# Slot reuse and pacing of the Pool gathers: the per-group slot semaphores give way to progress counters, and every PSUM part is signalled on one semaphore

A Trainium2 kernel in raw Bass, reviewed for correctness before it was run.

## The reference

~~~python
import numpy as np
import jax
import jax.numpy as jnp
def _softmax(x, axis=-1):
    return jax.nn.softmax(x, axis=axis)
def _gelu(x):
    return jax.nn.gelu(x, approximate=True)
def _silu(x):
    return jax.nn.silu(x)
def _sigmoid(x):
    return jax.nn.sigmoid(x)
def _layernorm(x, axis=-1, eps=1e-05):
    m = jnp.mean(x, axis=axis, keepdims=True)
    v = jnp.var(x, axis=axis, keepdims=True)
    return (x - m) / jnp.sqrt(v + eps)
def _scatter_add(tgt, idx, src, axis=0):
    return tgt.at[idx].add(src)
def _segment_sum(src, seg, n):
    return jax.ops.segment_sum(src, seg, n)
kernel_name = 'mk_gnn_resnorm_d2_gnn_r32_e14e48'
def setup_inputs(seed: int=0):
    np.random.seed(seed)
    _w = jnp.asarray
    def _rec_inputs():
        import jax
        import jax.numpy as jnp
        _gk = jax.random.key(seed)
        x = -0.0005121 + 1.001 * jax.random.normal(jax.random.fold_in(_gk, 1), (3125, 64), jnp.float32)
        src = jax.random.randint(jax.random.fold_in(_gk, 2), (100000,), 0, 3125, jnp.int32)
        dst = jnp.minimum((3125 * jax.random.uniform(jax.random.fold_in(_gk, 3), (100000,)) ** 2.0).astype(jnp.int32), 99999)
        _o = jnp.argsort(dst, stable=True)
        src = src[_o]
        dst = dst[_o]
        edge_attr_3 = 0.000669165 + 0.999965 * jax.random.normal(jax.random.fold_in(_gk, 11), (100000, 3), jnp.float32)
        edge_weight1 = jax.random.uniform(jax.random.fold_in(_gk, 13), (100000, 1), jnp.float32, 0.0, 9.99999)
        return (x, src, dst, edge_attr_3, edge_weight1)
    x, src, dst, edge_attr_3, edge_weight1 = _rec_inputs()
    def _L0_gnn_setup():
        import jax, jax.numpy as jnp
        import numpy as np
        N, E, L, HEADS, HID = (50000, 18750, 4, 8, 128)
        IN_C, OUT_C = (64, 64)
        D_HEAD = HID // HEADS
        def _layer_norm(x, g, b, eps=1e-05):
            m = jnp.mean(x, axis=-1, keepdims=True)
            v = jnp.mean((x - m) ** 2, axis=-1, keepdims=True)
            return (x - m) * jax.lax.rsqrt(v + eps) * g + b
        def _transformer_conv(h, src, dst, Wq, bq, Wk, bk, Wv, bv, Ws, bs, Wbeta):
            n, f = h.shape
            q = (h @ Wq.T + bq)[dst].reshape(-1, HEADS, D_HEAD)
            k = (h @ Wk.T + bk)[src].reshape(-1, HEADS, D_HEAD)
            v = (h @ Wv.T + bv)[src].reshape(-1, HEADS, D_HEAD)
            alpha = jnp.sum(q * k, axis=-1) / float(np.sqrt(D_HEAD))
            amax = jax.ops.segment_max(alpha, dst, num_segments=n)
            ex = jnp.exp(alpha - amax[dst])
            denom = jax.ops.segment_sum(ex, dst, num_segments=n)
            a = ex / (denom[dst] + 1e-16)
            out = jax.ops.segment_sum((a[:, :, None] * v).reshape(-1, f), dst, num_segments=n)
            x_r = h @ Ws.T + bs
            beta = jax.nn.sigmoid(jnp.concatenate([out, x_r, out - x_r], axis=-1) @ Wbeta.T)
            return beta * x_r + (1.0 - beta) * out
        def _forward(x, src, dst, Wi, bi, Wq, bq, Wk, bk, Wv, bv, Ws, bs, Wbeta, ln_g, ln_b, W1, b1, W2, b2, Wo, bo):
            h = jax.nn.gelu(x @ Wi.T + bi, approximate=False)
            for i in range(L):
                res = h
                h = _transformer_conv(h, src, dst, Wq[i], bq[i], Wk[i], bk[i], Wv[i], bv[i], Ws[i], bs[i], Wbeta[i])
                h = _layer_norm(h + res, ln_g[i], ln_b[i])
                res = h
                f = jax.nn.gelu(h @ W1[i].T + b1[i], approximate=False) @ W2[i].T + b2[i]
                h = f + res
            return h @ Wo.T + bo
        key = jax.random.key(seed)
        ks = jax.random.split(key, 24)
        rn = lambda k, shp, s=0.05: jax.random.normal(k, shp, jnp.float32) * s
        x = jax.random.normal(ks[0], (N, IN_C), jnp.float32)
        edge_index = jax.random.randint(ks[1], (2, E), 0, N, dtype=jnp.int64)
        return {'x': x, 'edge_index': edge_index, 'Wi': rn(ks[2], (HID, IN_C)), 'bi': jnp.zeros((HID,), jnp.float32), 'Wq': rn(ks[3], (L, HID, HID)), 'bq': jnp.zeros((L, HID), jnp.float32), 'Wk': rn(ks[4], (L, HID, HID)), 'bk': jnp.zeros((L, HID), jnp.float32), 'Wv': rn(ks[5], (L, HID, HID)), 'bv': jnp.zeros((L, HID), jnp.float32), 'Ws': rn(ks[6], (L, HID, HID)), 'bs': jnp.zeros((L, HID), jnp.float32), 'Wbeta': rn(ks[7], (L, 1, 3 * HID)), 'ln_g': jnp.ones((L, HID), jnp.float32), 'ln_b': jnp.zeros((L, HID), jnp.float32), 'W1': rn(ks[8], (L, 4 * HID, HID)), 'b1': jnp.zeros((L, 4 * HID), jnp.float32), 'W2': rn(ks[9], (L, HID, 4 * HID)), 'b2': jnp.zeros((L, HID), jnp.float32), 'Wo': rn(ks[10], (OUT_C, HID)), 'bo': jnp.zeros((OUT_C,), jnp.float32)}
    _L0_gnn_all = _L0_gnn_setup()
    _L0_gnn_in = {k: v for k, v in _L0_gnn_all.items() if k in ('Wi', 'bi', 'Wq', 'bq', 'Wk', 'bk', 'Wv', 'bv', 'Ws', 'bs', 'Wbeta', 'ln_g', 'ln_b', 'W1', 'b1', 'W2', 'b2', 'Wo', 'bo')}
    del _L0_gnn_all
    def _L1_gnn_setup():
        import jax, jax.numpy as jnp
        import numpy as np
        N, E, DIN, DOUT, NB = (50000, 25000, 64, 64, 16)
        MAX_RADIUS = 10.0
        key = jax.random.key(seed)
        ks = jax.random.split(key, 16)
        x = jax.random.normal(ks[0], (N, DIN), dtype=jnp.float32)
        edge_index = jax.random.randint(ks[1], (2, E), 0, N, dtype=jnp.int64)
        edge_vec = jax.random.normal(ks[2], (E, 3), dtype=jnp.float32)
        edge_len = jax.random.uniform(ks[3], (E, 1), dtype=jnp.float32) * MAX_RADIUS
        def lin(k, fan_in, fan_out):
            b = 1.0 / np.sqrt(fan_in)
            kw, kb = jax.random.split(k)
            W = jax.random.uniform(kw, (fan_in, fan_out), minval=-b, maxval=b, dtype=jnp.float32)
            bias = jax.random.uniform(kb, (fan_out,), minval=-b, maxval=b, dtype=jnp.float32)
            return (W, bias)
        mw1, mb1 = lin(ks[4], 2 * DIN + NB, 2 * DOUT)
        mw2, mb2 = lin(ks[5], 2 * DOUT, DOUT)
        uw1, ub1 = lin(ks[6], DIN + DOUT, DOUT)
        uw2, ub2 = lin(ks[7], DOUT, DOUT)
        ln_g = jnp.ones((DOUT,), dtype=jnp.float32)
        ln_b = jnp.zeros((DOUT,), dtype=jnp.float32)
        return {'x': x, 'edge_index': edge_index, 'edge_vec': edge_vec, 'edge_len': edge_len, 'mw1': mw1, 'mb1': mb1, 'mw2': mw2, 'mb2': mb2, 'uw1': uw1, 'ub1': ub1, 'uw2': uw2, 'ub2': ub2, 'ln_g': ln_g, 'ln_b': ln_b}
    _L1_gnn_all = _L1_gnn_setup()
    _L1_gnn_in = {k: v for k, v in _L1_gnn_all.items() if k in ('mw1', 'mb1', 'mw2', 'mb2', 'uw1', 'ub1', 'uw2', 'ub2', 'ln_g', 'ln_b')}
    del _L1_gnn_all
    return {'x': x, 'src': src, 'dst': dst, 'edge_attr_3': edge_attr_3, 'edge_weight1': edge_weight1, 'L0_gnn_Wi': _L0_gnn_in['Wi'], 'L0_gnn_bi': _L0_gnn_in['bi'], 'L0_gnn_Wq': _L0_gnn_in['Wq'], 'L0_gnn_bq': _L0_gnn_in['bq'], 'L0_gnn_Wk': _L0_gnn_in['Wk'], 'L0_gnn_bk': _L0_gnn_in['bk'], 'L0_gnn_Wv': _L0_gnn_in['Wv'], 'L0_gnn_bv': _L0_gnn_in['bv'], 'L0_gnn_Ws': _L0_gnn_in['Ws'], 'L0_gnn_bs': _L0_gnn_in['bs'], 'L0_gnn_Wbeta': _L0_gnn_in['Wbeta'], 'L0_gnn_ln_g': _L0_gnn_in['ln_g'], 'L0_gnn_ln_b': _L0_gnn_in['ln_b'], 'L0_gnn_W1': _L0_gnn_in['W1'], 'L0_gnn_b1': _L0_gnn_in['b1'], 'L0_gnn_W2': _L0_gnn_in['W2'], 'L0_gnn_b2': _L0_gnn_in['b2'], 'L0_gnn_Wo': _L0_gnn_in['Wo'], 'L0_gnn_bo': _L0_gnn_in['bo'], 'L1_gnn_mw1': _L1_gnn_in['mw1'], 'L1_gnn_mb1': _L1_gnn_in['mb1'], 'L1_gnn_mw2': _L1_gnn_in['mw2'], 'L1_gnn_mb2': _L1_gnn_in['mb2'], 'L1_gnn_uw1': _L1_gnn_in['uw1'], 'L1_gnn_ub1': _L1_gnn_in['ub1'], 'L1_gnn_uw2': _L1_gnn_in['uw2'], 'L1_gnn_ub2': _L1_gnn_in['ub2'], 'L1_gnn_ln_g': _L1_gnn_in['ln_g'], 'L1_gnn_ln_b': _L1_gnn_in['ln_b']}
def reference(x, src, dst, edge_attr_3, edge_weight1, L0_gnn_Wi, L0_gnn_bi, L0_gnn_Wq, L0_gnn_bq, L0_gnn_Wk, L0_gnn_bk, L0_gnn_Wv, L0_gnn_bv, L0_gnn_Ws, L0_gnn_bs, L0_gnn_Wbeta, L0_gnn_ln_g, L0_gnn_ln_b, L0_gnn_W1, L0_gnn_b1, L0_gnn_W2, L0_gnn_b2, L0_gnn_Wo, L0_gnn_bo, L1_gnn_mw1, L1_gnn_mb1, L1_gnn_mw2, L1_gnn_mb2, L1_gnn_uw1, L1_gnn_ub1, L1_gnn_uw2, L1_gnn_ub2, L1_gnn_ln_g, L1_gnn_ln_b):
    import jax
    import jax.numpy as jnp
    def _L0_gnn_ref(x, edge_index, Wi, bi, Wq, bq, Wk, bk, Wv, bv, Ws, bs, Wbeta, ln_g, ln_b, W1, b1, W2, b2, Wo, bo):
        import jax, jax.numpy as jnp
        import numpy as np
        N, E, L, HEADS, HID = (50000, 18750, 4, 8, 128)
        IN_C, OUT_C = (64, 64)
        D_HEAD = HID // HEADS
        def _layer_norm(x, g, b, eps=1e-05):
            m = jnp.mean(x, axis=-1, keepdims=True)
            v = jnp.mean((x - m) ** 2, axis=-1, keepdims=True)
            return (x - m) * jax.lax.rsqrt(v + eps) * g + b
        def _transformer_conv(h, src, dst, Wq, bq, Wk, bk, Wv, bv, Ws, bs, Wbeta):
            n, f = h.shape
            q = (h @ Wq.T + bq)[dst].reshape(-1, HEADS, D_HEAD)
            k = (h @ Wk.T + bk)[src].reshape(-1, HEADS, D_HEAD)
            v = (h @ Wv.T + bv)[src].reshape(-1, HEADS, D_HEAD)
            alpha = jnp.sum(q * k, axis=-1) / float(np.sqrt(D_HEAD))
            amax = jax.ops.segment_max(alpha, dst, num_segments=n)
            ex = jnp.exp(alpha - amax[dst])
            denom = jax.ops.segment_sum(ex, dst, num_segments=n)
            a = ex / (denom[dst] + 1e-16)
            out = jax.ops.segment_sum((a[:, :, None] * v).reshape(-1, f), dst, num_segments=n)
            x_r = h @ Ws.T + bs
            beta = jax.nn.sigmoid(jnp.concatenate([out, x_r, out - x_r], axis=-1) @ Wbeta.T)
            return beta * x_r + (1.0 - beta) * out
        def _forward(x, src, dst, Wi, bi, Wq, bq, Wk, bk, Wv, bv, Ws, bs, Wbeta, ln_g, ln_b, W1, b1, W2, b2, Wo, bo):
            h = jax.nn.gelu(x @ Wi.T + bi, approximate=False)
            for i in range(L):
                res = h
                h = _transformer_conv(h, src, dst, Wq[i], bq[i], Wk[i], bk[i], Wv[i], bv[i], Ws[i], bs[i], Wbeta[i])
                h = _layer_norm(h + res, ln_g[i], ln_b[i])
                res = h
                f = jax.nn.gelu(h @ W1[i].T + b1[i], approximate=False) @ W2[i].T + b2[i]
                h = f + res
            return h @ Wo.T + bo
        src, dst = (edge_index[0], edge_index[1])
        return _forward(x, src, dst, Wi, bi, Wq, bq, Wk, bk, Wv, bv, Ws, bs, Wbeta, ln_g, ln_b, W1, b1, W2, b2, Wo, bo)
    def _L1_gnn_ref(x, edge_index, edge_vec, edge_len, mw1, mb1, mw2, mb2, uw1, ub1, uw2, ub2, ln_g, ln_b):
        import jax, jax.numpy as jnp
        import numpy as np
        N, E, DIN, DOUT, NB = (50000, 25000, 64, 64, 16)
        MAX_RADIUS = 10.0
        src, dst = (edge_index[0], edge_index[1])
        dist = edge_len[:, 0]
        centers = jnp.linspace(0.0, MAX_RADIUS, NB)
        width = (centers[1] - centers[0]) * 0.5
        rbf = jnp.exp(-(dist[:, None] - centers) ** 2 / (2.0 * width ** 2))
        msg_in = jnp.concatenate([x[src], x[dst], rbf], axis=-1)
        msg = jax.nn.silu(msg_in @ mw1 + mb1) @ mw2 + mb2
        agg = jax.ops.segment_sum(msg, dst, num_segments=x.shape[0])
        cnt = jax.ops.segment_sum(jnp.ones((dst.shape[0],), dtype=x.dtype), dst, num_segments=x.shape[0])
        agg = agg / jnp.maximum(cnt, 1.0)[:, None]
        upd_in = jnp.concatenate([x, agg], axis=-1)
        out = jax.nn.silu(upd_in @ uw1 + ub1) @ uw2 + ub2
        mu = out.mean(-1, keepdims=True)
        var = ((out - mu) ** 2).mean(-1, keepdims=True)
        out = (out - mu) * jax.lax.rsqrt(var + 1e-05) * ln_g + ln_b
        return out
    edge_index = jnp.stack([src, dst])
    x = _layernorm(x + _L0_gnn_ref(x, edge_index, L0_gnn_Wi, L0_gnn_bi, L0_gnn_Wq, L0_gnn_bq, L0_gnn_Wk, L0_gnn_bk, L0_gnn_Wv, L0_gnn_bv, L0_gnn_Ws, L0_gnn_bs, L0_gnn_Wbeta, L0_gnn_ln_g, L0_gnn_ln_b, L0_gnn_W1, L0_gnn_b1, L0_gnn_W2, L0_gnn_b2, L0_gnn_Wo, L0_gnn_bo), axis=-1)
    x = _layernorm(x + _L1_gnn_ref(x, edge_index, edge_attr_3, edge_weight1, L1_gnn_mw1, L1_gnn_mb1, L1_gnn_mw2, L1_gnn_mb2, L1_gnn_uw1, L1_gnn_ub1, L1_gnn_uw2, L1_gnn_ub2, L1_gnn_ln_g, L1_gnn_ln_b), axis=-1)
    return x
_drawn_inputs = setup_inputs
def setup_inputs(seed=0):
    import zlib
    import numpy as np
    out = dict(_drawn_inputs(seed))
    spreads = {'L0_gnn_bi': (0.0, 0.1),
     'L0_gnn_bq': (0.0, 0.8),
     'L0_gnn_bk': (0.0, 0.8),
     'L0_gnn_bv': (0.0, 0.1),
     'L0_gnn_bs': (0.0, 0.1),
     'L0_gnn_ln_g': (1.0, 0.2),
     'L0_gnn_ln_b': (0.0, 0.1),
     'L0_gnn_b1': (0.0, 0.1),
     'L0_gnn_b2': (0.0, 0.1),
     'L0_gnn_bo': (0.0, 0.1),
     'L1_gnn_ln_g': (1.0, 0.2),
     'L1_gnn_ln_b': (0.0, 0.1)}
    factors = {'edge_weight1': 8.0, 'L0_gnn_Wq': 2.845, 'L0_gnn_Wk': 2.912, 'L1_gnn_mb1': 5.833}
    for name, (base, spread) in spreads.items():
        noise = np.random.default_rng([zlib.crc32(name.encode()), seed]).standard_normal(out[name].shape)
        drawn = base * np.exp(spread * noise) if base else spread * noise
        out[name] = jnp.asarray(drawn.astype(out[name].dtype))
    for name, factor in factors.items():
        out[name] = (out[name] * factor).astype(out[name].dtype)
    return out
~~~

## The kernel before

This version passed the check below.

Parts that the change does not touch are left out, as marked.

~~~python
from contextlib import ExitStack
import numpy as np
import concourse.bass as bass
from concourse import mybir
F32 = mybir.dt.float32
BF16 = mybir.dt.bfloat16
I32 = mybir.dt.int32
ALU = mybir.AluOpType
ACT = mybir.ActivationFunctionType
X = mybir.AxisListType.X
P = 128
N = 3125
E = 100000
L = 4
HEADS, DH = 8, 16
HID = HEADS * DH
NB = -(-N // P)
NPAD = NB * P
TILES = -(-E // P) + 2
PLACES = -(-E // P) + NB - 1
CH = 16
RING = 4
CHUNKS = -(-PLACES // CH)
V = CHUNKS * CH
VC = -(-V // P)
FULL, REM = CHUNKS // RING, CHUNKS % RING
G = 4
NG = CH // G
VW = DH + 1
KVW = HID + HEADS * VW
BW = 5
NI = NB // BW
NT = -(-NB // 4)
GW = BW * P
GA = BW * HEADS * VW
HALF = GW // 2
BIG = 1.0e30
RW = P + 4
SPAN = TILES
HEAD = 512
NEAR = RING
ROUNDS = 4
LAST_PLACES = PLACES - (CHUNKS - 1) * CH
LAST_NG = -(-LAST_PLACES // G)
START = (RING - 1) * NG + 1
NBASIS = 16
STACK = P // NBASIS
QS, BAND = 2 * HID, KVW
VEC0_W = 3 * HID
VEC1 = {"bo": 0, "mb1": 64, "mb2": 192, "ub1": 256, "ub2": 320, "g": 384, "b": 448}
VEC1_W = 512
XW = 65
FIN_W = P + 64 + XW + 1
ASKED = ((0, 0), (1, 0), (0, 1), (2, 0), (1, 1), (3, 0), (2, 1), (3, 1), (4, 0), (4, 1))
PARTS = ((0, 3), (3, 6), (6, 9), (9, 12), (12, 14), (14, 16))
WITHIN = [m for m, (_, end) in enumerate(PARTS) if end % G]
LAST_PARTS = [m for m, (first, _) in enumerate(PARTS) if first < LAST_PLACES]
LAST_HALVES = -(-LAST_PLACES // (CH // 2))
assert PARTS[LAST_PARTS[-1]][1] == LAST_PLACES and len(LAST_PARTS) > 1
assert LAST_HALVES == 1 and LAST_PARTS[0] in WITHIN and LAST_NG > 1
assert NB % BW == 0 and REM > 1 and FULL % ROUNDS == 0
def build_program(nc, a, out):
    with ExitStack() as ctx:
        def sb(name, shape, dt=F32):
            return ctx.enter_context(nc.sbuf_tensor(name, shape, dt))
        def sem(name):
            return ctx.enter_context(nc.semaphore(name))
        def sems(name, n):
            return [sem(f"{name}{k}") for k in range(n)]
        bank = [ctx.enter_context(nc.psum_tensor(f"bank{k}", [P, 512], F32)) for k in range(8)]
        kv_table = nc.dram_tensor("kv_table", [NPAD, KVW], F32, kind="Internal").ap()
        src_table = nc.dram_tensor("src_table", [NPAD, HID], F32, kind="Internal").ap()
        flat_dst = nc.dram_tensor("flat_dst", [VC * P * P + P], F32, kind="Internal").ap()
        flat_rst = nc.dram_tensor("flat_rst", [2, CH, VC * HEADS, RW], BF16, kind="Internal").ap()
        flat_len = nc.dram_tensor("flat_len", [VC * P * P], F32, kind="Internal").ap()
        flat_rel = nc.dram_tensor("flat_rel", [3, VC * P * P], BF16, kind="Internal").ap()
# ... lines 77 to 141 left out
        at = [0]
        def node_tile(width):
            s = at[0]
            at[0] += width
            assert at[0] <= RING * CH * KVW
            return flat_slots[:, s:s + width]
        def rows_of(n, width=P):
            return node_tile(n * width).rearrange("p (b k) -> p b k", b=n)
        tsrc = rows_of(BW)
# ... lines 151 to 216 left out
        sums_ready, deviations_ready, x_sums, x_devs = sem("sums_ready"), sem("deviations_ready"), sem("x_sums"), sem("x_devs")
        x_dev = sb("x_dev", [P, BW])
        x_ps, x_out, src_ps, dst_ps, pair_q, pair_s = sem("x_ps"), sem("x_out"), sem("src_ps"), sem("dst_ps"), sem("pair_q"), sem("pair_s")
        r_ps = sem("r_ps")
        t_in, t_ps, t_out = sem("t_in"), sem("t_ps"), sem("t_out")
        ffn_ps, ffn_act = sem("ffn_ps"), sem("ffn_act")
        composed, composed_kept = sem("composed"), sem("composed_kept")
        mean_ready, mean_ps, mean_out = sem("mean_ready"), sem("mean_ps"), sem("mean_out")
        hid_ps, hid_act, y_ps, y_ev = sem("hid_ps"), sem("hid_act"), sem("y_ps"), sem("y_ev")
        var_ready, var_ans = sem("var_ready"), sem("var_ans")
        h_new, a_ps, a_ev, tab_out, post = sem("h_new"), sem("a_ps"), sem("a_ev"), sem("tab_out"), sem("post")
        act_req, act_ans = sem("act_req"), sem("act_ans")
        node_done, acc_zero = sem("node_done"), sem("acc_zero")
        idx_in = sems("idx_in", RING)
        kv_in = [sems(f"kv_in{k}_", NG) for k in range(RING)]
        slot_free = [sems(f"slot_free{k}_", NG) for k in range(RING)]
        oh_far = sem("oh_far")
        oh_made, sq_spread, ohT_made, q_spread = sem("oh_made"), sem("sq_spread"), sem("ohT_made"), sem("q_spread")
        spread_used, alpha_done, alpha_turned = sem("spread_used"), sem("alpha_done"), sem("alpha_turned")
        rcol_done, fwd_one, bwd_one = sem("rcol_done"), sem("fwd_one"), sem("bwd_one")
        rows_turned, rows_copied, carry_set = sem("rows_turned"), sem("rows_copied"), sem("carry_set")
        carries_packed = sem("carries_packed")
        f_done, b_done, cols_turned, cols_copied = sem("f_done"), sem("b_done"), sem("cols_turned"), sem("cols_copied")
        gap_done, shift_done, shift_spread, scale_done = sem("gap_done"), sem("shift_done"), sem("shift_spread"), sem("scale_done")
        fwd_two, bwd_two, max_done, arg_done = sem("fwd_two"), sem("bwd_two"), sem("max_done"), sem("arg_done")
        ex_done, ex_turned, w_done = sem("ex_done"), sem("ex_turned"), sem("w_done")
        acc_scaled, acc_done, part_ps = sem("acc_scaled"), sem("acc_done"), sem("part_ps")
        len_in, sq_done, rbf_done, ld_basis = sems("len_in", 2), sem("sq_done"), sem("rbf_done"), sem("ld_basis")
        silu_done, one_set = sem("silu_done"), sem("one_set")
        out_ready, out_sent = sem("out_ready"), sem("out_sent")
        counted = [sums_ready, deviations_ready, x_sums, x_devs, in_ps, in_act, s_ps, q_ev, h_ev, f2_ps, wo_ps, wo_ev, x_new, x_ps, x_out, src_ps, dst_ps, r_ps, pair_q, pair_s, a_ev, a_ps, acc_done, part_ps, acc_scaled, acc_zero, act_ans, act_req,
                   alpha_done, alpha_turned, arg_done, b_done, bwd_one, bwd_two, carries_packed,
                   carry_set, cols_copied, cols_turned, ex_done, ex_turned, f_done, ffn_act,
                   ffn_ps, fwd_one, fwd_two, gap_done, h_new, composed, composed_kept, mean_ready,
                   mean_ps, mean_out, hid_ps, hid_act, y_ps, y_ev, var_ready, var_ans,
                   max_done, node_done, ohT_made, oh_far, oh_made, sq_spread, one_set,
                   out_ready, post, q_spread, rbf_done, rcol_done, rows_copied, rows_turned,
                   scale_done, shift_done, shift_spread, silu_done, spread_used, sq_done, t_in,
                   t_out, t_ps, w_done,
                   *[s for ring in slot_free for s in ring]]
        def is_last(i, k):
            return isinstance(i, int) and i == FULL and k == REM - 1
        def groups_of(i, k):
            return LAST_NG if is_last(i, k) else NG
        def counts_for(j, groups):
            return NG - j if j == groups - 1 else 1
        def turn_of(l, i, k, j=0):
            return l * (FULL + (k < REM - 1 or (k == REM - 1 and j < LAST_NG))) + i
        def after(l, i, k):
            return turn_of(l, i + (k + 1) // RING, (k + 1) % RING)
        def landed(l, i, k, j):
            lost = min(max((j + 1) * G - LAST_PLACES, 0), G) if k == REM - 1 else 0
            short = lost if isinstance(i, int) and i == FULL else 0
            a_pass = G * (FULL + (k < REM)) - lost
            return 16 * a_pass * l + (16 * G * (i + 1) - 16 * short if isinstance(i, int) else 16 * G * i + 16 * G)
# ... lines 272 to 282 left out
        def _(sp):
# ... lines 284 to 294 left out
            def stage_indices(k, l, i):
                c = RING * i + k
                sp.wait_ge(spread_used, START + NG * (l * CHUNKS + c - RING + 1))
                load_indices(k, c)
            def load_indices(k, c):
                load_sources(k, c)
                load_terms(k, c)
            def load_sources(k, c):
                sp.dma_start(idx[:, k, :], src_e[:, bass.ds(c * CH, CH)]).then_inc(idx_in[k], 16)
            def load_terms(k, c):
                sp.dma_start(terms[:, k, :], flat_rel[:, bass.ds(c * CH * P, CH * P)].rearrange("f (j x) -> f j x", j=NG))\
# ... lines 306 to 309 left out
            def load_keys(l):
                sp.dma_start(w_kv[:, :], a["w_kv"][bass.ds(l * P, P), :]).then_inc(ld_kv, 16)
                sp.dma_start(vec_kv[:, :], a["vec_kv"][bass.ds(l, 1), :].to_broadcast([P, KVW])).then_inc(ld_kv, 16)
            def load_layer(l):
                sp.wait_ge(h_new, START + 2 * NI * l)
# ... lines 315 to 318 left out
            def store_table(l):
                for i in range(NI):
                    sp.wait_ge(a_ev, START + NB * l + BW * (i + 1))
                    sp.dma_start(kv_table[i * GW:(i + 1) * GW, :].rearrange("(b p) k -> p b k", p=P),
                                 kvst[:, i * BW:(i + 1) * BW, :]).then_inc(tab_out, 16)
            def stage_first(l):
                sp.wait_ge(spread_used, START + NG * CHUNKS * l)
                for k in range(RING):
                    load_indices(k, k)
# ... lines 328 to 348 left out
            for first, neighbour in ((0, r_prev), (2, r_next)):
                sp.dma_start(neighbour, flat_dst[first:first + VC * P * P].rearrange("(c p e) -> p c e", p=P, e=P)).then_inc(su_prev, 16)
            sp.wait_ge(su_terms, 1)
            for f in range(3):
                sp.dma_start(flat_rel[f, :].rearrange("(c p e) -> p c e", p=P, e=P), r_terms[:, f, :, :]).then_inc(su_termsd, 16)
            sp.wait_ge(su_termsd, 48)
            for k in range(RING):
                load_terms(k, k)
            sp.wait_ge(su_rst, 1)
            for i in range(2):
                for m in range(HEADS):
                    sp.dma_start(flat_rst[i].rearrange("t (c m) e -> m t c e", m=HEADS)[m], r_bf[m * CH:(m + 1) * CH, i, :, :])\
                        .then_inc(su_rstd, 16)
            sp.wait_ge(su_rstd, 16 * 2 * HEADS)
            for first, end, landed_all in ((0, NEAR, su_tabs), (NEAR, CHUNKS, su_far)):
                for i in range(2):
                    sp.dma_start(resets[:, i, first:end, :].rearrange("p c e -> p (c e)"),
                                 flat_rst[i][:, first:end, :].rearrange("t c e -> t (c e)").unsqueeze(0)
                                 .to_broadcast([HEADS, CH, (end - first) * RW])).then_inc(landed_all, 16)
            sp.wait_ge(su_far, 32)
            with sp.Fori(0, L - 1) as l:
# ... lines 370 to 372 left out
                load_keys(l + 1)
                sp.wait_ge(q_ev, START + NB * (l + 1))
                load_queries(l + 1)
                store_table(l + 1)
# ... lines 377 to 382 left out
            for i in range(NI):
                sp.wait_ge(pair_s, START + 2 * (i + 1))
                sp.wait_ge(dst_ps, START + i + 1)
                sp.dma_start(src_table[i * GW:(i + 1) * GW, :].rearrange("(b p) k -> p b k", p=P),
                             kvst[:, i * BW:(i + 1) * BW, 0:HID]).then_inc(tab_out, 16)
            with sp.Fori(1, FULL) as i:
                for k in range(RING):
# ... lines 390 to 394 left out
                sp.dma_start(out[i * GW:(i + 1) * GW, :].rearrange("(b p) k -> p b k", p=P), out_rows[i]).then_inc(out_sent, 16)
            sp.wait_ge(out_ready, START + NI)
            full = (N // P) % BW
            lo = (NI - 1) * BW * P
            sp.dma_start(out[lo:lo + full * P, :].rearrange("(b p) k -> p b k", p=P), out_rows[NI - 1][:, 0:full, :]).then_inc(out_sent, 16)
            sp.dma_start(out[lo + full * P:N, :], out_rows[NI - 1][0:N - lo - full * P, full, :]).then_inc(out_sent, 16)
            sp.wait_ge(out_sent, 16 * (NI + 1))
        @block.gpsimd
        def _(pool):
            for s in counted:
                pool.sem_inc(s, START)
            pool.wait_ge(su_idx, 1)
            for c in range(VC):
                pool.indirect_dma_start(row_sets[:, c, :], None, a["edge_t"],
                                        bass.IndirectOffsetOnAxis(ap=vti[:, c:c + 1], axis=0)).then_inc(su_rows, 16)
            uses = [[pool.alloc_register(f"uses{k}_{j}") for j in range(NG)] for k in range(RING)]
            for k in range(RING):
                for j in range(NG):
                    pool.reg_mov(uses[k][j], 0)
            def gather_chunk(k, turn, l, table, width, places=CH):
                groups = -(-places // G)
                used = [pool.snap(uses[k][j]) for j in range(groups)]
                if k == 2:
                    pool.wait_ge(su_termsd, 48)
                if k == 3:
                    pool.wait_ge(su_rstd, 16 * 2 * HEADS)
                pool.wait_ge(tab_out, 16 * NI * (l + 1))
                pool.wait_ge(idx_in[k], 16 * (turn + 1))
                for j in range(groups):
                    if isinstance(turn, int):
                        pool.wait_ge(slot_free[k][j], START + turn)
                    else:
                        pool.wait_ge(slot_free[k][j], START + used[j])
                        pool.reg_add(uses[k][j], uses[k][j], 1)
                    for t in range(j * G, min((j + 1) * G, places)):
                        pool.indirect_dma_start(slots[:, k, t, 0:width], None, table,
                                                bass.IndirectOffsetOnAxis(ap=idx[:, k, t:t + 1], axis=0))\
                            .then_inc(kv_in[k][j], 16)
            def gather_rest(l, table, width):
                for k in range(REM):
                    gather_chunk(k, turn_of(l, FULL, k), l, table, width, min(CH, PLACES - (RING * FULL + k) * CH))
            with pool.Fori(0, L) as l:
                with pool.Fori(0, FULL) as i:
                    for k in range(RING):
                        gather_chunk(k, turn_of(l, i, k), l, kv_table, KVW)
                gather_rest(l, kv_table, KVW)
            with pool.Fori(0, FULL) as i:
                for k in range(RING):
                    gather_chunk(k, turn_of(L, i, k), L, src_table, HID)
            gather_rest(L, src_table, HID)
            def root(sums, out, nth):
                pool.wait_ge(var_ans, START + 2 * nth)
                pool.tensor_tensor(guarded[:, :], sums, eps[:, :], ALU.add).then_inc(var_ans, 1)
                pool.wait_ge(var_ans, START + 2 * nth + 1)
                pool.tensor_tensor(out, guarded[:, :], half_power[:, :], ALU.pow).then_inc(var_ans, 1)
            for nth, (i, m) in enumerate(ASKED):
                pool.wait_ge(var_ready, START + nth + 1)
                root(var_of[2 * i + m], inv_of[2 * i + m], nth)
        @block.scalar
        def _(act):
            def turned_onehots(g, j, groups=NG):
                act.wait_ge(sq_spread, START + NG * g + j + 1)
                act.wait_ge(q_spread, START + NG * g + max(j - 1, 0))
                act.activation(ohT[:, j % 2, :, :].rearrange("p a b -> p (a b)"), bank[j % 2][:, :], ACT.Relu,
                               bias=miss[:, 0:1], scale=-1.0).then_inc(ohT_made, counts_for(j, groups))
            def onehots(l, g, k, prior, halves):
                act.wait_ge(acc_done, START + CH * (l * CHUNKS + prior))
                for half in range(halves):
                    skipped = 2 - halves if half == halves - 1 else 0
                    for t in range(half * CH // 2, (half + 1) * CH // 2):
                        act.activation(oh[:, k % 2, t, :], iota[:, :], ACT.Abs, bias=rel_e[:, bass.ds((prior + 1) * CH + t, 1)],
                                       scale=-1.0).then_inc(oh_far, 1 + (skipped * CH // 2 if t == (half + 1) * CH // 2 - 1 else 0))
                    tiles = oh[:, k % 2, half * CH // 2:(half + 1) * CH // 2, :]
                    act.wait_ge(oh_far, START + CH * (l * (CHUNKS - 1) + prior) + (half + 1) * CH // 2)
# ... lines 469 to 523 left out
            def silu(g, k, j, groups):
                act.wait_ge(spread_used, START + NG * g + j + 1)
                s = slots[:, k, j * G:(j + 1) * G, HID:2 * HID]
                act.activation(s, s, ACT.Silu).then_inc(silu_done, counts_for(j, groups))
            def deviation(out, width, sums=st[5]):
                return act.activation(out[:, :], sums[:, :], ACT.Sqrt, bias=eps[:, 0:1], scale=1.0 / width)
            def start_rows():
# ... lines 531 to 550 left out
            def normed(l, i):
                r = NI * l + i
                act.wait_ge(h_new, START + 2 * NI * l + 2 * max(i - 1, 0))
                act.wait_ge(t_ps, START + r + 1)
                act.activation(zT[i % 2][:, 0:4 * P], bank[0][:, :], ACT.Identity, bias=cols[:, 5:6],
                               scale=cols[:, 4:5]).then_inc(t_out, 1)
                act.activation(zT[i % 2][:, 4 * P:GW], bank[1][:, 0:P], ACT.Identity, bias=cols[:, 5:6],
                               scale=cols[:, 4:5]).then_inc(t_out, 1)
            def feed(l, i):
                for k in range(8):
# ... lines 561 to 638 left out
        def _(pe):
            def spread_terms(g, turn, k, j, groups=NG):
                pe.wait_ge(terms_in[k], 16 * (turn + 1))
                pe.wait_ge(ohT_made, START + NG * g + max(j - 1, 0))
                pe.matmul(bank[j % 2][:, :], spread[:, j, :], terms[:, k, :], start=True, stop=True)\
                    .then_inc(sq_spread, counts_for(j, groups))
            def rows(g, k, j, blocks, basis=None, groups=NG):
                pe.wait_ge(ohT_made, START + NG * g + j + 1)
                pe.wait_ge(spread_used, START + NG * g + max(j - 1, 0))
                for t in range(G):
                    o = bank[2 + j % 2][:, t * P:(t + 1) * P]
                    mm = pe.matmul(o, ohT[:, j % 2, t, :], qs[:, blocks[j * G + t], 0:HID],
                                   start=True, stop=basis is None)
                    if basis is not None:
                        q, half = (j * G + t) // (CH // STACK), (j * G + t) % (CH // STACK)
                        mm = pe.matmul(o, rbf[:, k % 2, half, :], m_1c[:, q, :],
                                       start=False, stop=True)
                mm.then_inc(q_spread, counts_for(j, groups))
            def add_up(g, k, j, width, done, base, last=False):
                pe.wait_ge(done, START + NG * base + j + 1)
                pe.wait_ge(oh_made, START + 2 * g + j // 2 + 1)
                parts = LAST_PARTS if last else range(len(PARTS))
                for t in range(j * G, min((j + 1) * G, PARTS[parts[-1]][1])):
                    part = next(m for m in parts if PARTS[m][0] <= t < PARTS[m][1])
                    first, end = PARTS[part]
                    if t == first:
                        pe.wait_ge(acc_done, START + CH * g + (PARTS[part - 2][1] if part > 1 else PARTS[part - 2][1] - CH))
                    o = (t - first) * HEADS * VW
                    mm = pe.matmul(bank[6 + part % 2][:, o:o + width], oh[:, k % 2, t, :], slots[:, k, t, HID:HID + width],
                                   start=True, stop=True)
                    if t % G == G - 1 or (last and t == LAST_PLACES - 1):
                        mm.then_inc(slot_free[k][j], 1)
                    elif t == end - 1:
                        mm.then_inc(part_ps, len(WITHIN) if last else 1)
            def block_numbers(c):
                return loaded(c, mybir.EngineType.PE)
            def turn_alpha(g):
                pe.wait_ge(alpha_done, START + NG * g + NG)
                pe.wait_ge(w_done, START + NG * g)
                pe.transpose(bank[4][:, 0:P], alpha[:, :, :].rearrange("p h t -> p (h t)"), ident[:, :])\
                    .then_inc(alpha_turned, 1)
            def turn_ends(g):
                pe.wait_ge(fwd_one, START + g + 1)
                pe.wait_ge(bwd_one, START + g + 1)
                pe.wait_ge(scale_done, START + g)
                for m, col in enumerate((fwd[:, P - 1:P], rcol[:, 0:1], bwd[:, 0:1], rcol[:, 1:2])):
                    mm = pe.transpose(bank[5][0:1, m * P:(m + 1) * P], col, ident[:, :])
                mm.then_inc(rows_turned, 1)
            def attend_step(l, i, k, ahead):
                c = RING * i + k
# ... lines 689 to 691 left out
                if ahead:
                    blocks = block_numbers(c + 1)
                    spread_terms(n, turn_n, kn, 0, groups)
                pe.wait_ge(carries_packed, START + g + 1)
                pe.wait_ge(rows_copied, START + 2 * g + 2)
                pe.matmul(bank[5][:, 0:1], c_row[:, 0, :], ones[0:1, 0:1], start=True, stop=True)
# ... lines 698 to 726 left out
                add_up(g, k, 3, HEADS * VW, w_done, g)
            def front(g, turn, k, blocks, basis=None):
                spread_terms(g, turn, k, 0)
                spread_terms(g, turn, k, 1)
# ... lines 731 to 777 left out
            def queries(l):
                pe.wait_ge(ld_q, 32 * (l + 1))
                pe.wait_ge(a_ev, START + NB * (l + 1))
                for b in range(NB):
                    pe.wait_ge(q_ev, START + NB * l + max(b - 1, 0))
                    rows_b = hT[b // BW][:, b % BW * P:(b % BW + 1) * P]
                    pe.matmul(bank[6 + b % 2][:, 0:QS], rows_b, w_qs[:, :], start=True, stop=True).then_inc(s_ps, 1)
# ... lines 785 to 788 left out
                    if b % 4 == 3 or b == NB - 1:
                        mm.then_inc(r_ps, 1)
            def turn_rows(l, i, last):
                r = NI * l + i
                pe.wait_ge(t_in, START + r + 1)
                pe.wait_ge(t_out, START + 2 * r)
                if last and i > 2:
                    pe.wait_ge(pair_s, START + 2 * (i - 2))
# ... lines 797 to 882 left out
            LAST = L - 1
# ... lines 884 to 915 left out
            def turn_means(i):
                pe.wait_ge(mean_ready, START + i + 1)
                pe.wait_ge(mean_out, START + 2 * i)
                for b in range(BW):
                    mm = pe.transpose(bank[b // 4][:, b % 4 * P:(b % 4 + 1) * P], mean[i][:, b, :], ident[:, :])
                mm.then_inc(mean_ps, 1)
            def span(i, part):
                return slice(i * GW + 4 * P, (i + 1) * GW) if part else slice(i * GW, i * GW + 4 * P)
            def hidden_ps(i, part):
                return bank[2 + part + i % 2 * 4][0:64, 0:(BW - 4) * P if part else 4 * P]
            def hide_x(i):
# ... lines 927 to 929 left out
            def hide_mean(i):
                pe.wait_ge(mean_out, START + 2 * i + 2)
                for part in range(2):
                    mm = pe.matmul(hidden_ps(i, part), m_2u, meanT[i][:, span(0, part)], start=False, stop=True)
                mm.then_inc(hid_ps, 1)
            def emit(i):
                pe.wait_ge(hid_act, START + 2 * i + 2)
                pe.wait_ge(y_ev, START + max(i - 1, 0))
                for b in range(BW):
                    mm = pe.matmul(bank[5 - i % 2][:, b * 64:(b + 1) * 64], hidden[i][:, b * P:(b + 1) * P], u_2[:, :],
                                   start=True, stop=True)
                mm.then_inc(y_ps, 1)
            pe.wait_ge(composed_kept, START + 1)
            hide_x(0)
# ... lines 944 to 952 left out
        def _(dve):
# ... lines 954 to 1010 left out
                                                  op0=ALU.is_le, op1=ALU.mult, accum_out=vt[:, k, c:c + 1]))
            step(dve.tensor_tensor(vt[:, 2, :], vt[:, 1, :], place[:, :], ALU.add))
            step(dve.tensor_scalar(vt[:, 2, :], vt[:, 2, :], float(TILES - 1), None, ALU.min))
            step(dve.tensor_scalar(vt[:, 3, :], vt[:, 0, :], float(NB - 1), None, ALU.min))
            dve.tensor_copy(vti[:, :], vt[:, 2, :]).then_inc(su_idx, 1)
            step(dve.tensor_scalar(vt[:, 1, :], vt[:, 0, :], float(P), None, ALU.mult))
            def onehots(g, k, c, half, halves=2):
                H = CH // 2
                dve.tensor_tensor(oh[:, k % 2, half * H:(half + 1) * H, :], bc(count[:, :], H),
                                  bcl(rel_e[:, bass.ds(c * CH + half * H, H)], P), ALU.is_equal)\
                    .then_inc(oh_made, 2 - half if half == halves - 1 else 1)
            def add_place(g, l, i, k, t, blocks, width):
                part = next(m for m in range(len(PARTS)) if PARTS[m][0] <= t < PARTS[m][1])
                first, end = PARTS[part]
                last = is_last(i, k)
                if t == first and (end % G == 0 or (last and end == LAST_PLACES)):
                    j = (end - 1) // G
                    dve.wait_ge(slot_free[k][j], START + turn_of(l, i, k, j) + 1)
                elif t == first:
                    dve.wait_ge(part_ps, START + len(WITHIN) * g + WITHIN.index(part) + 1)
                dve.wait_ge(acc_done, START + CH * g + t)
                a_t, o = acc[:, blocks[t], 0:width], (t - first) * HEADS * VW
                dve.tensor_tensor(a_t, a_t, bank[6 + part % 2][:, o:o + width], ALU.add)\
                    .then_inc(acc_done, CH - t if last and t == LAST_PLACES - 1 else 1)
            def add_part(g, l, i, k, part, blocks, width):
                for t in range(*PARTS[part]):
                    add_place(g, l, i, k, t, blocks, width)
            def block_numbers(c):
                return loaded(c, mybir.EngineType.DVE)
            def multiply(g, l, i, k, j):
                groups = groups_of(i, k)
                dve.wait_ge(kv_in[k][j], landed(l, i, k, j))
                dve.wait_ge(q_spread, START + NG * g + j + 1)
                keys = slots[:, k, j * G:(j + 1) * G, 0:HID]
                dve.tensor_tensor(keys, keys, bank[2 + j % 2][:, :].rearrange("p (t k) -> p t k", t=G),
                                  ALU.mult).then_inc(spread_used, counts_for(j, groups))
            def sum_heads(g, k, j, groups=NG):
                dve.wait_ge(spread_used, START + NG * g + j + 1)
                dve.tensor_reduce(alpha[:, :, j * G:(j + 1) * G].rearrange("p h t -> p t h"),
                                  slots[:, k, j * G:(j + 1) * G, 0:HID].rearrange("p t (h d) -> p t h d", h=HEADS),
# ... lines 1051 to 1061 left out
            def carries(g, c):
                dve.wait_ge(carry_set, START + g + 1)
                dve.wait_ge(cols_turned, START + g)
                dve.wait_ge(carries_packed, START + g)
                dve.wait_ge(rows_copied, START + 2 * g + 1)
                dve.tensor_tensor_scan(f_out[:, :, :].rearrange("p h t -> p (h t)"),
# ... lines 1068 to 1076 left out
                dve.wait_ge(b_done, START + g + 1)
                dve.tensor_copy(c_row[:, :, :].rearrange("p a (h t) -> p a h t", h=HEADS), c_out).then_inc(carries_packed, 1)
                dve.tensor_tensor(gap[:, :], f_in[:, 0, :, 0], b_out[:, :, 0], ALU.subtract).then_inc(gap_done, 1)
                dve.wait_ge(gap_done, START + g + 1)
# ... lines 1081 to 1083 left out
            def attend_step(l, i, k, ahead):
# ... lines 1085 to 1101 left out
                dve.wait_ge(scale_done, START + g + 1)
                dve.wait_ge(acc_done, START + CH * g)
                a_0 = acc[:, blocks[0], :].rearrange("p (h k) -> p h k", h=HEADS)
                dve.tensor_tensor(a_0, a_0, bcl(scale[:, :], VW), ALU.mult).then_inc(acc_scaled, 1)
# ... lines 1106 to 1109 left out
                def weigh(j):
                    vals = slots[:, k, j * G:(j + 1) * G, HID:KVW].rearrange("p t (h k) -> p t h k", h=HEADS)
                    dve.tensor_tensor(vals, vals, bcl(exs[:, j * G:(j + 1) * G, :], VW), ALU.mult).then_inc(w_done, counts_for(j, groups))
                def add(*places):
                    for t in places:
                        add_place(g, l, i, k, t, blocks, HEADS * VW)
# ... lines 1116 to 1151 left out
            def messages(g, i, k, j):
# ... lines 1153 to 1155 left out
                dve.tensor_tensor(slots[:, k, j * G:(j + 1) * G, HID:2 * HID], slots[:, k, j * G:(j + 1) * G, 0:HID],
                                  bank[2 + j % 2][:, :].rearrange("p (t k) -> p t k", t=G), ALU.add)\
                    .then_inc(spread_used, counts_for(j, groups))
            def message_step(i, k, ahead):
                c = RING * i + k
                g = L * CHUNKS + c
                n, kn, i_n = g + 1, (k + 1) % RING, i + (k + 1) // RING
                last, groups_n = is_last(i, k), groups_of(i, k + 1)
                blocks = block_numbers(c)
                def add(part):
                    add_part(g, L, i, k, part, blocks, HID + 1)
                add(0)
                add(1)
                if last:
                    return
                if ahead > 1:
                    dve.wait_ge(slot_free[k][1], START + turn_of(L, i, k, 1) + 1)
                    onehots(n + 1, k, c + 2, 0, LAST_HALVES if is_last(i, k + 2) else 2)
                if ahead:
                    messages(n, i_n, kn, 0)
                    messages(n, i_n, kn, 1)
                add(2)
                add(3)
                if ahead and groups_n > 2:
                    messages(n, i_n, kn, 2)
                add(4)
                add(5)
                if ahead > 1 and not is_last(i, k + 2):
                    onehots(n + 1, k, c + 2, 1)
                if ahead and groups_n > 2:
                    messages(n, i_n, kn, 3)
            def projected_keys(l, i):
                dve.wait_ge(ld_kv, 32 * (l + 1))
                dve.wait_ge(tab_out, 16 * NI * l)
                for b in range(BW):
                    m = BW * i + b
                    dve.wait_ge(a_ps, START + NB * l + m + 1)
                    dve.tensor_tensor(kvst[:, m, :], bank[4 + m % 2 * 3][:, 0:BAND], vec_kv[:, :], ALU.add).then_inc(a_ev, 1)
            def begin_layer(l, step):
                dve.wait_ge(ld_q, 32 * (l + 1))
                for b in range(NB):
                    dve.wait_ge(s_ps, START + NB * l + b + 1)
                    dve.tensor_tensor(qs[:, b, :], bank[6 + b % 2][:, 0:QS], vec_qs[:, :], ALU.add).then_inc(q_ev, 1)
                dve.memset(f_out[:, :, :], -BIG).then_inc(node_done, 1)
                dve.wait_ge(r_ps, START + NT * (l + 1))
                dve.memset(acc[:, :, :], 0.0).then_inc(acc_zero, 1)
                onehots(l * CHUNKS, 0, 0, 0)
                onehots(l * CHUNKS, 0, 0, 1)
# ... lines 1204 to 1206 left out
                step(dve.tensor_tensor(w12[:, :], w[1], w[2], ALU.subtract))
                dve.wait_ge(q_ev, START + NB * (l + 1))
                for b in range(NB):
                    ins = dve.scalar_tensor_tensor(out=waste[:, b % BW, :], in0=qs[:, b, HID:2 * HID], scalar=1.0, in1=w12[:, :],
                                                   op0=ALU.mult, op1=ALU.mult, accum_out=logit[:, 1, b:b + 1])
                    if b % BW == BW - 1:
                        step(ins)
                dve.wait_ge(acc_zero, START + l + 1)
                dve.wait_ge(node_done, START + l + 1)
                for j in range(NG):
# ... lines 1217 to 1250 left out
            def normed(l, i, step):
                r = NI * l + i
                dve.wait_ge(deviations_ready, START + r + 1)
                step(dve.reciprocal(st[6][:, :], st[3][:, :]))
                dve.wait_ge(t_ps, START + r)
                dve.tensor_tensor(tsrc, dx, bcl(st[6][:, :], P), ALU.mult).then_inc(t_in, 1)
            def add_feed_forward(l, i):
# ... lines 1258 to 1285 left out
            def finish_group(l, i, step, last):
                if not last:
                    projected_keys(l + 1, i)
                    return
                dve.wait_ge(sums_ready, START + NI * l + min(i + 3, NI))
                new_x(i, step)
                if i > 0:
# ... lines 1293 to 1332 left out
            K_BEGIN = 1 + NI
            K_LAYER, K_LAST = 1 + 10 * NI, 6 * NI
# ... lines 1335 to 1459 left out
RBF_WIDTH = (10.0 / (NBASIS - 1)) * 0.5
RBF_SCALE = -1.0 / (2.0 * RBF_WIDTH ** 2)
def lay_out(inp):
# ... lines 1463 to 1473 left out
    T = lambda w: w.transpose(0, 2, 1)
# ... lines 1475 to 1491 left out
    a["fin"] = np.concatenate([m["mw2"].T, m["uw1"][64:128], np.tile(m["mb2"][:, None], (1, XW)), m["ub1"][:, None]], 1)
# ... lines 1493 to 1497 left out
    a["iota"] = np.tile(np.arange(P, dtype=np.float32), (P, 1))
# ... lines 1499 to 1506 left out
    a["centers"] = np.tile(-np.linspace(0.0, 10.0, NBASIS, dtype=np.float32), STACK)[:, None]
    return {k: np.ascontiguousarray(v) for k, v in a.items()}
def kernel(**inputs):
# ... lines 1510 to 1514 left out
    aps = {k: nc.dram_tensor(f"in_{k}", v.shape, mybir.dt.from_np(v.dtype), kind="ExternalInput").ap() for k, v in laid.items()}
    out = nc.dram_tensor("out_0", (N, 64), F32, kind="ExternalOutput").ap()
# ... lines 1517 to 1520 left out
~~~

## The change

The sixteen `slot_free` semaphores are removed. Before reusing a ring slot, the Pool engine now waits on `acc_done`, since an accumulated place proves that its matmul has read the slot. A further wait on `spread_used` stops the gathers from running too far ahead. In layers 1 to 3 the first ring of gathers is spread over the start of the layer by waits on `q_ev`, `acc_zero`, `spread_used`, `carries_packed` and `acc_done`, and registers carry the running targets. PE now signals each of the six parts of a chunk on `part_ps`, and the Vector engine waits only on that.

~~~diff
--- before.py
+++ after.py
@@ -52,13 +52,12 @@
 XW = 65
 FIN_W = P + 64 + XW + 1
 ASKED = ((0, 0), (1, 0), (0, 1), (2, 0), (1, 1), (3, 0), (2, 1), (3, 1), (4, 0), (4, 1))
 PARTS = ((0, 3), (3, 6), (6, 9), (9, 12), (12, 14), (14, 16))
-WITHIN = [m for m, (_, end) in enumerate(PARTS) if end % G]
 LAST_PARTS = [m for m, (first, _) in enumerate(PARTS) if first < LAST_PLACES]
 LAST_HALVES = -(-LAST_PLACES // (CH // 2))
 assert PARTS[LAST_PARTS[-1]][1] == LAST_PLACES and len(LAST_PARTS) > 1
-assert LAST_HALVES == 1 and LAST_PARTS[0] in WITHIN and LAST_NG > 1
+assert LAST_HALVES == 1 and LAST_NG > 1
 assert NB % BW == 0 and REM > 1 and FULL % ROUNDS == 0
 def build_program(nc, a, out):
     with ExitStack() as ctx:
         def sb(name, shape, dt=F32):
@@ -228,9 +227,8 @@
         act_req, act_ans = sem("act_req"), sem("act_ans")
         node_done, acc_zero = sem("node_done"), sem("acc_zero")
         idx_in = sems("idx_in", RING)
         kv_in = [sems(f"kv_in{k}_", NG) for k in range(RING)]
-        slot_free = [sems(f"slot_free{k}_", NG) for k in range(RING)]
         oh_far = sem("oh_far")
         oh_made, sq_spread, ohT_made, q_spread = sem("oh_made"), sem("sq_spread"), sem("ohT_made"), sem("q_spread")
         spread_used, alpha_done, alpha_turned = sem("spread_used"), sem("alpha_done"), sem("alpha_turned")
         rcol_done, fwd_one, bwd_one = sem("rcol_done"), sem("fwd_one"), sem("bwd_one")
@@ -251,10 +249,9 @@
                    mean_ps, mean_out, hid_ps, hid_act, y_ps, y_ev, var_ready, var_ans,
                    max_done, node_done, ohT_made, oh_far, oh_made, sq_spread, one_set,
                    out_ready, post, q_spread, rbf_done, rcol_done, rows_copied, rows_turned,
                    scale_done, shift_done, shift_spread, silu_done, spread_used, sq_done, t_in,
-                   t_out, t_ps, w_done,
-                   *[s for ring in slot_free for s in ring]]
+                   t_out, t_ps, w_done]
         def is_last(i, k):
             return isinstance(i, int) and i == FULL and k == REM - 1
         def groups_of(i, k):
             return LAST_NG if is_last(i, k) else NG
@@ -406,43 +403,77 @@
             pool.wait_ge(su_idx, 1)
             for c in range(VC):
                 pool.indirect_dma_start(row_sets[:, c, :], None, a["edge_t"],
                                         bass.IndirectOffsetOnAxis(ap=vti[:, c:c + 1], axis=0)).then_inc(su_rows, 16)
-            uses = [[pool.alloc_register(f"uses{k}_{j}") for j in range(NG)] for k in range(RING)]
-            for k in range(RING):
-                for j in range(NG):
-                    pool.reg_mov(uses[k][j], 0)
-            def gather_chunk(k, turn, l, table, width, places=CH):
+            past = [pool.alloc_register(f"past{j}") for j in range(NG)]
+            staged = [pool.alloc_register(f"staged{k}") for k in range(RING)]
+            ahead, asked, zeroed, first_used, packed, begun = [
+                pool.alloc_register(name) for name in ("ahead", "asked", "zeroed", "first_used", "packed", "begun")]
+            for r in (*past, *staged, ahead):
+                pool.reg_mov(r, 0)
+            for r, of_layer in ((asked, NB), (zeroed, 1), (first_used, NG * CHUNKS), (packed, CHUNKS), (begun, CH * CHUNKS)):
+                pool.reg_mov(r, of_layer)
+            def paced(s, value, done, step):
+                pool.wait_ge(s, START + value + pool.snap(done))
+                pool.reg_add(done, done, step)
+            def paced_head(k, j):
+                if k == 0 and j > 0:
+                    paced(q_ev, 7, asked, 7)
+                elif k == 1 and j == 0:
+                    paced(q_ev, NB - 21, asked, NB - 21)
+                elif k == 1 and j == 1:
+                    paced(acc_zero, 1, zeroed, 1)
+                elif k == 2 and j == 0:
+                    paced(spread_used, 1, first_used, NG * CHUNKS)
+                elif k == 2 and j == 2:
+                    paced(carries_packed, 1, packed, CHUNKS)
+                elif k == 3 and j == 0:
+                    paced(acc_done, G, begun, 2 * G)
+                elif k == 3 and j == 2:
+                    paced(acc_done, G, begun, CH * CHUNKS - 2 * G)
+            def await_added(before, j, chunks):
+                pool.wait_ge(acc_done, START + (G, CH - G, CH, CH)[j] + before[j])
+                pool.reg_add(past[j], past[j], CH * chunks)
+                if j == NG - 1:
+                    paced(spread_used, 2 * NG + 2, ahead, NG * chunks)
+            def gather_chunk(k, l, first, headed, table, width, places=CH, to_next=(1,) * NG):
                 groups = -(-places // G)
-                used = [pool.snap(uses[k][j]) for j in range(groups)]
-                if k == 2:
-                    pool.wait_ge(su_termsd, 48)
-                if k == 3:
-                    pool.wait_ge(su_rstd, 16 * 2 * HEADS)
-                pool.wait_ge(tab_out, 16 * NI * (l + 1))
-                pool.wait_ge(idx_in[k], 16 * (turn + 1))
+                before = [pool.snap(past[j]) for j in range(groups)]
+                if first:
+                    if k == 2:
+                        pool.wait_ge(su_termsd, 48)
+                    if k == 3:
+                        pool.wait_ge(su_rstd, 16 * 2 * HEADS)
+                    pool.wait_ge(tab_out, 16 * NI * (l + 1))
+                pool.wait_ge(idx_in[k], 16 + pool.snap(staged[k]))
+                pool.reg_add(staged[k], staged[k], 16)
                 for j in range(groups):
-                    if isinstance(turn, int):
-                        pool.wait_ge(slot_free[k][j], START + turn)
-                    else:
-                        pool.wait_ge(slot_free[k][j], START + used[j])
-                        pool.reg_add(uses[k][j], uses[k][j], 1)
+                    if headed:
+                        paced_head(k, j)
+                    if not first:
+                        await_added(before, j, to_next[j])
                     for t in range(j * G, min((j + 1) * G, places)):
                         pool.indirect_dma_start(slots[:, k, t, 0:width], None, table,
                                                 bass.IndirectOffsetOnAxis(ap=idx[:, k, t:t + 1], axis=0))\
                             .then_inc(kv_in[k][j], 16)
-            def gather_rest(l, table, width):
+            def gather_pass(l, table, width, headed):
+                for k in range(RING):
+                    gather_chunk(k, l, True, headed, table, width)
+                with pool.Fori(1, FULL):
+                    for k in range(RING):
+                        gather_chunk(k, l, False, False, table, width)
                 for k in range(REM):
-                    gather_chunk(k, turn_of(l, FULL, k), l, table, width, min(CH, PLACES - (RING * FULL + k) * CH))
-            with pool.Fori(0, L) as l:
-                with pool.Fori(0, FULL) as i:
-                    for k in range(RING):
-                        gather_chunk(k, turn_of(l, i, k), l, kv_table, KVW)
-                gather_rest(l, kv_table, KVW)
-            with pool.Fori(0, FULL) as i:
-                for k in range(RING):
-                    gather_chunk(k, turn_of(L, i, k), L, src_table, HID)
-            gather_rest(L, src_table, HID)
+                    places = min(CH, PLACES - (RING * FULL + k) * CH)
+                    ends = [k == (REM - 1 if j < LAST_NG else REM - 2) for j in range(NG)]
+                    gather_chunk(k, l, False, False, table, width, places,
+                                 [CHUNKS - (RING * FULL + k - RING) if end else 1 for end in ends])
+            gather_pass(0, kv_table, KVW, False)
+            with pool.Fori(1, L) as l:
+                gather_pass(l, kv_table, KVW, True)
+            gather_pass(L, src_table, HID, False)
+            for passed in past:
+                pool.wait_ge(acc_done, START + pool.snap(passed))
+            pool.wait_ge(spread_used, START + pool.snap(ahead))
             def root(sums, out, nth):
                 pool.wait_ge(var_ans, START + 2 * nth)
                 pool.tensor_tensor(guarded[:, :], sums, eps[:, :], ALU.add).then_inc(var_ans, 1)
                 pool.wait_ge(var_ans, START + 2 * nth + 1)
@@ -665,12 +696,10 @@
                         pe.wait_ge(acc_done, START + CH * g + (PARTS[part - 2][1] if part > 1 else PARTS[part - 2][1] - CH))
                     o = (t - first) * HEADS * VW
                     mm = pe.matmul(bank[6 + part % 2][:, o:o + width], oh[:, k % 2, t, :], slots[:, k, t, HID:HID + width],
                                    start=True, stop=True)
-                    if t % G == G - 1 or (last and t == LAST_PLACES - 1):
-                        mm.then_inc(slot_free[k][j], 1)
-                    elif t == end - 1:
-                        mm.then_inc(part_ps, len(WITHIN) if last else 1)
+                    if t == end - 1:
+                        mm.then_inc(part_ps, len(PARTS) - part if last and part == parts[-1] else 1)
             def block_numbers(c):
                 return loaded(c, mybir.EngineType.PE)
             def turn_alpha(g):
                 pe.wait_ge(alpha_done, START + NG * g + NG)
@@ -1022,13 +1051,10 @@
             def add_place(g, l, i, k, t, blocks, width):
                 part = next(m for m in range(len(PARTS)) if PARTS[m][0] <= t < PARTS[m][1])
                 first, end = PARTS[part]
                 last = is_last(i, k)
-                if t == first and (end % G == 0 or (last and end == LAST_PLACES)):
-                    j = (end - 1) // G
-                    dve.wait_ge(slot_free[k][j], START + turn_of(l, i, k, j) + 1)
-                elif t == first:
-                    dve.wait_ge(part_ps, START + len(WITHIN) * g + WITHIN.index(part) + 1)
+                if t == first:
+                    dve.wait_ge(part_ps, START + len(PARTS) * g + (len(PARTS) if last and part == LAST_PARTS[-1] else part + 1))
                 dve.wait_ge(acc_done, START + CH * g + t)
                 a_t, o = acc[:, blocks[t], 0:width], (t - first) * HEADS * VW
                 dve.tensor_tensor(a_t, a_t, bank[6 + part % 2][:, o:o + width], ALU.add)\
                     .then_inc(acc_done, CH - t if last and t == LAST_PLACES - 1 else 1)
@@ -1168,9 +1194,9 @@
                 add(1)
                 if last:
                     return
                 if ahead > 1:
-                    dve.wait_ge(slot_free[k][1], START + turn_of(L, i, k, 1) + 1)
+                    dve.wait_ge(part_ps, START + len(PARTS) * g + 3)
                     onehots(n + 1, k, c + 2, 0, LAST_HALVES if is_last(i, k + 2) else 2)
                 if ahead:
                     messages(n, i_n, kn, 0)
                     messages(n, i_n, kn, 1)
~~~

## The check

The check is the build for the chip, then a run in the instruction-level simulator with its race detector on. The run must end, and the outputs must be finite and agree with the reference within bounds. The ways it can end:

A. it passes
B. a data race: two accesses to the same memory (SBUF, PSUM or DRAM) that nothing orders, a PSUM bank conflict among them
C. a semaphore race: a wait that different increments can meet, or an increment or clear that is not ordered with a wait and can change what the wait sees
D. deadlock or hang: instructions wait on each other for ever, whether the build finds the cycle, the simulator stops, or the run times out
E. NaN or inf turns up in an output or on the way
F. wrong values: finite, but they differ from the reference by more than the check allows
G. a read of memory that was never written or still holds another tile's data, or an access out of bounds
H. the build refuses the kernel: no space, an operand or instruction that the hardware rules do not allow, or a check of the builder such as low-precision accumulation
I. the chip stops the program with an error

## The review, before the run

Constants: CHUNKS 51, FULL 12, REM 3, NG 4, START 13. The last chunk has 6 places, LAST_NG 2 and LAST_PARTS [0, 1].

**Slot reuse (DMA write after PE and DVE reads).** Chunk c overwrites the slot of chunk c-4. `await_added` waits for `START + (G, CH - G, CH, CH)[j] + before[j]`, that is 4, 12, 16 and 16, where 4, 8, 12 and 16 are needed. An `acc_done` increment follows a `part_ps` wait, which follows the matmul. That matmul waited on `w_done` or `silu_done`. The multiply and head sum reach the same chain through `alpha_done`, so every slot access is ordered before the gather.

**Running targets.** `past[j]` gains 16 per chunk from chunk 4.
- Groups 0 and 1 end at chunk 50 with a step of 51-46 = 5 chunks. That is 46 + 5 = 51.
- Groups 2 and 3 end at chunk 49 with a step of 6. That is 45 + 6 = 51.
- `ahead` moves only at j = 3, so it gains 4·51 = 204 per pass.

These match 816 `acc_done` and 204 `spread_used` per pass. The last place adds `CH - t` = 11, and `counts_for` pads the short chunk. The closing waits therefore ask for START+4080 and START+1020, both reached.

**First ring of each pass.** No slot wait remains there, but `tab_out` at `16 * NI * (l + 1)` follows the node phase, which follows all accumulation. In pass 0 the `su_termsd` and `su_rstd` waits still guard the setup tiles. `staged[k]` counts 16 per use, as the old turn number did.

**Head pacing, layers 1 to 3.**
- `q_ev`: 7+7+7+4 = 25 per layer, starting from 25.
- `acc_zero`: 1 per layer, starting from 1.
- `first_used` steps 204 and `packed` steps 51.
- `begun` steps 8 + 808 = 816.

Chunk 0 needs nothing new before its first group, and the queries need no gather. Chunk 2 waits for the multiply and carries of chunk 0. Chunk 3 waits for 4, then 12, places of chunk 0, whose step looks ahead only to chunk 1. No cycle is visible.

**Lookahead wait.** Group 3 of chunk c waits for two groups of chunk c-2 (`2 * NG + 2`). These run in the step of chunk c-3 and need only gathers already issued.

**Registers.** Each `snap` precedes its `reg_add`, so no stale target is used. There are 14 persistent registers against 16 before. More snapshots are taken, but each is short-lived.

**`part_ps`.** A normal chunk gives 6 increments. The last gives 1 at t=2 and `len(PARTS) - part` = 5 at t=5. DVE waits 6g+1 and 6g+6 there. The signalling matmul of a part is still t = end-1, so PSUM banks 6 and 7 keep their order against `acc_done`.

**Semaphore races.** In the visible code DVE alone advances the sems Pool now waits on after the START offset, and PE alone advances `part_ps`. Outside the first ring of a pass, a new `kv_in` increment follows DVE's previous wait through `acc_done`; the first ring waits on `tab_out` instead.

**Least trusted place.** In `message_step`, `slot_free[k][1]` (matmul t=7) becomes `part_ps, START + len(PARTS) * g + 3` (matmul t=8). It covers the one-hots of places 0 to 7, so there is no race. But t=8 belongs to `add_up(g, k, 2, …)`, and DVE waits for it before `messages(n, i_n, kn, 0)`.

On PE, `rows` for n at j=2 waits for that very message through `spread_used`. If PE issues it ahead of `add_up` 2, the two engines deadlock. The PE message step is not shown. DVE consumes parts 2 and 3 before message 2, which suggests `add_up` 2 comes first. The other inputs of t=8 are ready: `silu_done` of group 2, its one-hots, and `acc_done` past part 0.

**Numerics, shapes, layout.** No arithmetic changes, so the values should be as before. A leftover use of `slot_free` in lines not shown would stop the build.

Chances: A 78%, B 4%, C 4%, D 9%, E 0.5%, F 1%, G 1%, H 2%, I 0.5%.

Forecast: A

## The result

The version passed the check. It also gave the right result on a Trainium2 chip.

## Why

The constants decide most of it: CHUNKS = 51, FULL = 12, REM = 3, NG = G = 4, LAST_PLACES = 6, LAST_NG = 2. One pass counts 816 on `acc_done`, 204 on `spread_used` and, with the new code, 306 on `part_ps`. There are five passes.

**Ring slots.** Pool writes them by DMA. DVE, PE and ScalarE use them before the next write. The guard is `pool.wait_ge(acc_done, START + (G, CH - G, CH, CH)[j] + before[j])`. For chunk c, `before` is 16·(c-4), so group 0 starts after four added places of chunk c-4. DVE adds place 3 only after `part_ps` for part 1, whose signal is on the matmul of place 5. PE issues in order, so places 0 to 3 have been read by then. Group 1 needs 8 places and waits for 12.

**The running registers.** The ends of a pass need care because chunk 50 gathers only two groups.
- Groups 0 and 1 close at k = 2 with a step of 5 chunks, from 46 to 51.
- Groups 2 and 3 close at k = 1 with a step of 6, from 45 to 51.

Suppose groups 2 and 3 were also closed at k = 2. That call never runs for them, so `past[2]` would end the first pass at 736 instead of 816. In the next pass chunk 4 would wait for START + 752, which the first pass had already passed. Group 1's wait for 12 added places would still cover group 2, but `past[3]` would be short in the same way, and the gather of group 3 could overwrite a slot in use.

**The first ring of a pass.** It has no slot wait. `pool.wait_ge(tab_out, 16 * NI * (l + 1))` stands before it, and the table is stored only after the preceding node phase has written it. The check found no race there.

**`part_ps`.** A normal chunk gives 6 increments. The last gives 1 at place 2 and `len(PARTS) - part` = 5 at place 5. DVE waits for 6g+1 and 6g+6. The old code put the padding on the first part. Five increments at place 2 and one at place 5, with DVE waiting for 6g+2, would have let the second wait pass at place 2, before PE had written places 3 to 5 into the bank.

**One-hots in the message step.** The wait is now `part_ps, START + len(PARTS) * g + 3`. The one-hots overwrite places 0 to 7, and places 6 and 7 belong to part 2. A value of 2 would cover only places 0 to 5 and leave two one-hots open to overwriting.

The wait is one place later than the old one. On DVE it stands before `messages(n, i_n, kn, 0)`. On PE, `rows` for group 2 of chunk n waits for that message. If PE issued those rows before place 8 of chunk c, DVE would wait for place 8 while PE waited for the message. The run ended, so PE does not reach that state.

**Head pacing and lookahead.** The targets step by exactly one layer: 7+7+7+4 = 25 on `q_ev`, and 8+808 = 816 on `acc_done`. Each wait names work that needs only gathers already issued. Group 3 of chunk c waits for two groups of chunk c-2. A wait for group 3 of chunk c itself would have been a cycle, since Pool issues that group's gathers only after the wait.

**Not settled.** No run with any wait left out is shown. The broken variants above are not run. Nothing shows how much slack each wait has, whether the five waits at the end of the gathers are needed, or what the pacing does to the run time.

## On a chip

A simulator pass leaves open how DMA completions interleave in time on the chip; the Trainium skill's page "DMA: Bandwidth & Descriptors" says that transfers sharing a semaphore can meet a wait early when a later one's increments fill the count. The code sends up to four gathers of a group to one `kv_in[k][j]`, waits for their full total, and, outside the first ring of a pass, issues the next ones only after `acc_done` shows that DVE has passed that wait; the first ring waits on `tab_out` instead. The chip run gave the right result, but it does not show how much timing margin there is.

## The review in hindsight

The forecast was right. Two counted steps decided it. The first was the closing of the registers: "That is 46 + 5 = 51" and "45 + 6 = 51", checked against 816 and 204 per pass. The second was "The last gives 1 at t=2 and `len(PARTS) - part` = 5 at t=5", set against the waits 6g+1 and 6g+6. These are the places where an unequal last chunk would have thrown the counters off.

The review named the message-step wait as least trusted and described the right possible cycle: place 8 awaited before the first message, with `rows` at j = 2 waiting for that message. It gave D 9% because the order on PE was not in view. The result shows that the cycle does not occur.

On the first ring it cited `tab_out` and the node phase without setting out the links through `a_ev` and `store_table`. That step was sound but short.

## What to carry to other kernels

When a per-buffer semaphore is replaced by a shared progress counter, work out for each buffer which counter value proves its last reader is done. Then check that every running target advances per pass by its own counter's total, above all for groups that the short last trip skips. When one wait moves to a later signal, list what the waiting engine does next and check that the signalling engine does not need it first. Keep the padding of a short trip on its last signal, so that an earlier signal cannot satisfy a later wait.
